# Cell setup: slot and spill matmuls of the per-cell table build reorganised into wide accumulations plus a later spreading step through SBUF

A Trainium2 kernel in raw Bass, reviewed for correctness before it was run.

## The reference

~~~python
import numpy as np
import jax
import jax.numpy as jnp
def _softmax(x, axis=-1):
    return jax.nn.softmax(x, axis=axis)
def _gelu(x):
    return jax.nn.gelu(x, approximate=True)
def _silu(x):
    return jax.nn.silu(x)
def _sigmoid(x):
    return jax.nn.sigmoid(x)
def _layernorm(x, axis=-1, eps=1e-05):
    m = jnp.mean(x, axis=axis, keepdims=True)
    v = jnp.var(x, axis=axis, keepdims=True)
    return (x - m) / jnp.sqrt(v + eps)
def _scatter_add(tgt, idx, src, axis=0):
    return tgt.at[idx].add(src)
def _segment_sum(src, seg, n):
    return jax.ops.segment_sum(src, seg, n)
kernel_name = 'mk_gnn_preln_d4_gnn_r8_df3647'
def setup_inputs(seed: int=0):
    np.random.seed(seed)
    _w = jnp.asarray
    def _rec_inputs():
        import jax
        import jax.numpy as jnp
        _gk = jax.random.key(seed)
        x = -0.000202 + 1 * jax.random.normal(jax.random.fold_in(_gk, 1), (12500, 64), jnp.float32)
        src = jax.random.randint(jax.random.fold_in(_gk, 2), (200000,), 0, 12500, jnp.int32)
        dst = jnp.minimum((12500 * jax.random.uniform(jax.random.fold_in(_gk, 3), (200000,)) ** 2.0).astype(jnp.int32), 99999)
        _o = jnp.argsort(dst, stable=True)
        src = src[_o]
        dst = dst[_o]
        edge_attr_64 = -8.16379e-05 + 0.999858 * jax.random.normal(jax.random.fold_in(_gk, 12), (200000, 64), jnp.float32)
        edge_attr_8 = 0.000398945 + 1.00003 * jax.random.normal(jax.random.fold_in(_gk, 13), (200000, 8), jnp.float32)
        return (x, src, dst, edge_attr_64, edge_attr_8)
    x, src, dst, edge_attr_64, edge_attr_8 = _rec_inputs()
    def _L0_gnn_setup():
        import jax, jax.numpy as jnp
        import numpy as np
        BN_EPS = 1e-05
        def _batchnorm(x, gamma, beta):
            m = jnp.mean(x, axis=0)
            v = jnp.var(x, axis=0)
            return (x - m) * jax.lax.rsqrt(v + BN_EPS) * gamma + beta
        N, E, D = (12500, 200000, 64)
        key = jax.random.key(seed)
        ks = jax.random.split(key, 6)
        return {'node_feats': jax.random.normal(ks[0], (N, D), dtype=jnp.float32), 'edge_feats': jax.random.normal(ks[1], (E, D), dtype=jnp.float32), 'src': jax.random.randint(ks[2], (E,), 0, N, dtype=jnp.int32), 'dst': jax.random.randint(ks[3], (E,), 0, N, dtype=jnp.int32), 'eps': jnp.zeros((1,), dtype=jnp.float32), 'W1': jax.random.normal(ks[4], (D, 2 * D), dtype=jnp.float32) * (1.0 / np.sqrt(D)), 'b1': jnp.zeros((2 * D,), dtype=jnp.float32), 'gamma1': jnp.ones((2 * D,), dtype=jnp.float32), 'beta1': jnp.zeros((2 * D,), dtype=jnp.float32), 'W2': jax.random.normal(ks[5], (2 * D, D), dtype=jnp.float32) * (1.0 / np.sqrt(2 * D)), 'b2': jnp.zeros((D,), dtype=jnp.float32), 'gamma2': jnp.ones((D,), dtype=jnp.float32), 'beta2': jnp.zeros((D,), dtype=jnp.float32)}
    _L0_gnn_all = _L0_gnn_setup()
    _L0_gnn_in = {k: v for k, v in _L0_gnn_all.items() if k in ('eps', 'W1', 'b1', 'gamma1', 'beta1', 'W2', 'b2', 'gamma2', 'beta2')}
    del _L0_gnn_all
    def _L1_gnn_setup():
        import jax, jax.numpy as jnp
        import numpy as np
        N_NODES = 6250
        E_EDGES = 100000
        IN_F = 64
        OUT_F = 64
        EDGE_F = 8
        key = jax.random.key(seed)
        ks = jax.random.split(key, 6)
        x = jax.random.normal(ks[0], (N_NODES, IN_F), dtype=jnp.float32)
        edge_index = jax.random.randint(ks[1], (2, E_EDGES), 0, N_NODES, dtype=jnp.int64)
        edge_attr = jax.random.normal(ks[2], (E_EDGES, EDGE_F), dtype=jnp.float32)
        fan_in1 = 2 * IN_F + EDGE_F
        W1 = jax.random.normal(ks[3], (fan_in1, OUT_F), dtype=jnp.float32) / np.sqrt(fan_in1)
        b1 = jnp.zeros((OUT_F,), dtype=jnp.float32)
        W2 = jax.random.normal(ks[4], (OUT_F, OUT_F), dtype=jnp.float32) / np.sqrt(OUT_F)
        b2 = jnp.zeros((OUT_F,), dtype=jnp.float32)
        return {'x': x, 'edge_index': edge_index, 'edge_attr': edge_attr, 'W1': W1, 'b1': b1, 'W2': W2, 'b2': b2}
    _L1_gnn_all = _L1_gnn_setup()
    _L1_gnn_in = {k: v for k, v in _L1_gnn_all.items() if k in ('W1', 'b1', 'W2', 'b2')}
    del _L1_gnn_all
    def _L2_gnn_setup():
        import jax, jax.numpy as jnp
        import numpy as np
        N_NODES = 12500
        N_EDGES = 200000
        D = 64
        def _sage_layer(h, src, dst, W_self, W_neigh, b, n_nodes):
            msg = h[src]
            agg = jax.ops.segment_sum(msg, dst, num_segments=n_nodes)
            deg = jax.ops.segment_sum(jnp.ones((src.shape[0], 1), h.dtype), dst, num_segments=n_nodes)
            h_neigh = agg / jnp.maximum(deg, 1.0)
            return h @ W_self + h_neigh @ W_neigh + b
        key = jax.random.key(seed)
        ks = jax.random.split(key, 9)
        x = jax.random.normal(ks[0], (N_NODES, D), dtype=jnp.float32)
        src = jax.random.randint(ks[1], (N_EDGES,), 0, N_NODES, dtype=jnp.int64)
        dst = jax.random.randint(ks[2], (N_EDGES,), 0, N_NODES, dtype=jnp.int64)
        s = 1.0 / np.sqrt(D)
        W_self1 = jax.random.normal(ks[3], (D, D), dtype=jnp.float32) * s
        W_neigh1 = jax.random.normal(ks[4], (D, D), dtype=jnp.float32) * s
        b1 = jnp.zeros((D,), dtype=jnp.float32)
        W_self2 = jax.random.normal(ks[5], (D, D), dtype=jnp.float32) * s
        W_neigh2 = jax.random.normal(ks[6], (D, D), dtype=jnp.float32) * s
        b2 = jnp.zeros((D,), dtype=jnp.float32)
        return {'x': x, 'src': src, 'dst': dst, 'W_self1': W_self1, 'W_neigh1': W_neigh1, 'b1': b1, 'W_self2': W_self2, 'W_neigh2': W_neigh2, 'b2': b2}
    _L2_gnn_all = _L2_gnn_setup()
    _L2_gnn_in = {k: v for k, v in _L2_gnn_all.items() if k in ('W_self1', 'W_neigh1', 'b1', 'W_self2', 'W_neigh2', 'b2')}
    del _L2_gnn_all
    def _L3_gnn_setup():
        import jax, jax.numpy as jnp
        import numpy as np
        N_NODES = 6250
        N_EDGES = 100000
        D = 64
        key = jax.random.key(seed)
        k1, k2, k3 = jax.random.split(key, 3)
        x = jax.random.normal(k1, (N_NODES, D), dtype=jnp.float32)
        edge_index = jax.random.randint(k2, (2, N_EDGES), 0, N_NODES, dtype=jnp.int64)
        W = jax.random.normal(k3, (D, D), dtype=jnp.float32) * (1.0 / np.sqrt(D))
        b = jnp.zeros((D,), dtype=jnp.float32)
        return {'x': x, 'edge_index': edge_index, 'W': W, 'b': b}
    _L3_gnn_all = _L3_gnn_setup()
    _L3_gnn_in = {k: v for k, v in _L3_gnn_all.items() if k in ('W', 'b')}
    del _L3_gnn_all
    return {'x': x, 'src': src, 'dst': dst, 'edge_attr_64': edge_attr_64, 'edge_attr_8': edge_attr_8, 'L0_gnn_eps': _L0_gnn_in['eps'], 'L0_gnn_W1': _L0_gnn_in['W1'], 'L0_gnn_b1': _L0_gnn_in['b1'], 'L0_gnn_gamma1': _L0_gnn_in['gamma1'], 'L0_gnn_beta1': _L0_gnn_in['beta1'], 'L0_gnn_W2': _L0_gnn_in['W2'], 'L0_gnn_b2': _L0_gnn_in['b2'], 'L0_gnn_gamma2': _L0_gnn_in['gamma2'], 'L0_gnn_beta2': _L0_gnn_in['beta2'], 'L1_gnn_W1': _L1_gnn_in['W1'], 'L1_gnn_b1': _L1_gnn_in['b1'], 'L1_gnn_W2': _L1_gnn_in['W2'], 'L1_gnn_b2': _L1_gnn_in['b2'], 'L2_gnn_W_self1': _L2_gnn_in['W_self1'], 'L2_gnn_W_neigh1': _L2_gnn_in['W_neigh1'], 'L2_gnn_b1': _L2_gnn_in['b1'], 'L2_gnn_W_self2': _L2_gnn_in['W_self2'], 'L2_gnn_W_neigh2': _L2_gnn_in['W_neigh2'], 'L2_gnn_b2': _L2_gnn_in['b2'], 'L3_gnn_W': _L3_gnn_in['W'], 'L3_gnn_b': _L3_gnn_in['b']}
def reference(x, src, dst, edge_attr_64, edge_attr_8, L0_gnn_eps, L0_gnn_W1, L0_gnn_b1, L0_gnn_gamma1, L0_gnn_beta1, L0_gnn_W2, L0_gnn_b2, L0_gnn_gamma2, L0_gnn_beta2, L1_gnn_W1, L1_gnn_b1, L1_gnn_W2, L1_gnn_b2, L2_gnn_W_self1, L2_gnn_W_neigh1, L2_gnn_b1, L2_gnn_W_self2, L2_gnn_W_neigh2, L2_gnn_b2, L3_gnn_W, L3_gnn_b):
    import jax
    import jax.numpy as jnp
    def _L0_gnn_ref(node_feats, edge_feats, src, dst, eps, W1, b1, gamma1, beta1, W2, b2, gamma2, beta2):
        import jax, jax.numpy as jnp
        import numpy as np
        BN_EPS = 1e-05
        def _batchnorm(x, gamma, beta):
            m = jnp.mean(x, axis=0)
            v = jnp.var(x, axis=0)
            return (x - m) * jax.lax.rsqrt(v + BN_EPS) * gamma + beta
        N = node_feats.shape[0]
        msg = node_feats[src] + edge_feats
        agg_sum = jax.ops.segment_sum(msg, dst, num_segments=N)
        deg = jax.ops.segment_sum(jnp.ones((src.shape[0],), dtype=node_feats.dtype), dst, num_segments=N)
        agg_mean = agg_sum / jnp.maximum(deg, 1.0)[:, None]
        h = (1.0 + eps[0]) * node_feats + agg_mean
        h = jax.nn.relu(_batchnorm(h @ W1 + b1, gamma1, beta1))
        h = jax.nn.relu(_batchnorm(h @ W2 + b2, gamma2, beta2))
        return h
    def _L1_gnn_ref(x, edge_index, edge_attr, W1, b1, W2, b2):
        import jax, jax.numpy as jnp
        import numpy as np
        N_NODES = 6250
        E_EDGES = 100000
        IN_F = 64
        OUT_F = 64
        EDGE_F = 8
        src, dst = (edge_index[0], edge_index[1])
        msg_input = jnp.concatenate([x[src], x[dst], edge_attr], axis=1)
        h = jax.nn.relu(msg_input @ W1 + b1)
        msg = h @ W2 + b2
        out = jax.ops.segment_sum(msg, dst, num_segments=x.shape[0])
        return out
    def _L2_gnn_ref(x, src, dst, W_self1, W_neigh1, b1, W_self2, W_neigh2, b2):
        import jax, jax.numpy as jnp
        import numpy as np
        N_NODES = 12500
        N_EDGES = 200000
        D = 64
        def _sage_layer(h, src, dst, W_self, W_neigh, b, n_nodes):
            msg = h[src]
            agg = jax.ops.segment_sum(msg, dst, num_segments=n_nodes)
            deg = jax.ops.segment_sum(jnp.ones((src.shape[0], 1), h.dtype), dst, num_segments=n_nodes)
            h_neigh = agg / jnp.maximum(deg, 1.0)
            return h @ W_self + h_neigh @ W_neigh + b
        n = x.shape[0]
        h = _sage_layer(x, src, dst, W_self1, W_neigh1, b1, n)
        h = _sage_layer(h, src, dst, W_self2, W_neigh2, b2, n)
        return h
    def _L3_gnn_ref(x, edge_index, W, b):
        import jax, jax.numpy as jnp
        import numpy as np
        N_NODES = 6250
        N_EDGES = 100000
        D = 64
        N = x.shape[0]
        E = edge_index.shape[1]
        dtype = x.dtype
        loop = jnp.arange(N, dtype=edge_index.dtype)
        row = jnp.concatenate([edge_index[0], loop])
        col = jnp.concatenate([edge_index[1], loop])
        ew = jnp.ones((E + N,), dtype=dtype)
        deg = jax.ops.segment_sum(ew, col, num_segments=N)
        dinv = jnp.where(deg > 0, jax.lax.rsqrt(deg), jnp.zeros_like(deg))
        norm = dinv[row] * ew * dinv[col]
        h = x @ W
        msg = norm[:, None] * h[row]
        agg = jax.ops.segment_sum(msg, col, num_segments=N)
        identity = x
        out = jax.nn.relu(agg + b) + identity
        return out
    edge_index = jnp.stack([src, dst])
    h = jnp.maximum(_layernorm(x, axis=-1), 0.0)
    x = x + _L0_gnn_ref(h, edge_attr_64, src, dst, L0_gnn_eps, L0_gnn_W1, L0_gnn_b1, L0_gnn_gamma1, L0_gnn_beta1, L0_gnn_W2, L0_gnn_b2, L0_gnn_gamma2, L0_gnn_beta2)
    h = jnp.maximum(_layernorm(x, axis=-1), 0.0)
    x = x + _L1_gnn_ref(h, edge_index, edge_attr_8, L1_gnn_W1, L1_gnn_b1, L1_gnn_W2, L1_gnn_b2)
    h = jnp.maximum(_layernorm(x, axis=-1), 0.0)
    x = x + _L2_gnn_ref(h, src, dst, L2_gnn_W_self1, L2_gnn_W_neigh1, L2_gnn_b1, L2_gnn_W_self2, L2_gnn_W_neigh2, L2_gnn_b2)
    h = jnp.maximum(_layernorm(x, axis=-1), 0.0)
    x = x + _L3_gnn_ref(h, edge_index, L3_gnn_W, L3_gnn_b)
    return x
_drawn_inputs = setup_inputs
def setup_inputs(seed=0):
    import zlib
    import numpy as np
    out = dict(_drawn_inputs(seed))
    spreads = {'L0_gnn_b1': (0.0, 0.8),
     'L0_gnn_gamma1': (1.0, 0.2),
     'L0_gnn_beta1': (0.0, 0.1),
     'L0_gnn_b2': (0.0, 0.8),
     'L0_gnn_gamma2': (1.0, 0.2),
     'L0_gnn_beta2': (0.0, 0.1),
     'L1_gnn_b1': (0.0, 0.1),
     'L1_gnn_b2': (0.0, 0.1),
     'L2_gnn_b1': (0.0, 0.706),
     'L2_gnn_b2': (0.0, 0.8),
     'L3_gnn_b': (0.0, 0.8)}
    factors = {}
    for name, (base, spread) in spreads.items():
        noise = np.random.default_rng([zlib.crc32(name.encode()), seed]).standard_normal(out[name].shape)
        drawn = base * np.exp(spread * noise) if base else spread * noise
        out[name] = jnp.asarray(drawn.astype(out[name].dtype))
    for name, factor in factors.items():
        out[name] = (out[name] * factor).astype(out[name].dtype)
    return out
~~~

## The kernel before

This version passed the check below.

Parts that the change does not touch are left out, as marked.

~~~python
from contextlib import ExitStack
import numpy as np
import concourse.bass as bass
import concourse.mybir as mybir
F32 = mybir.dt.float32
BF16 = mybir.dt.bfloat16
FP8 = mybir.dt.float8e4
I16 = mybir.dt.int16
I32 = mybir.dt.int32
ALU = mybir.AluOpType
ACT = mybir.ActivationFunctionType
AX = mybir.AxisListType
P = 128
NODES, EDGES, D = 12500, 200000, 64
WINDOWS = -(-NODES // P)
TILES = 8
GROUP = P * TILES
GROUPS = -(-EDGES // GROUP)
SLOTS = 4
ROUNDS = GROUPS // SLOTS
CHUNKS = 7
CW = WINDOWS // CHUNKS
PAIRS = CW // 2
CC = CW * D
HALF = GROUPS // 2
SCHED = 4
COUNTS = (1 << 24) - 1
EDGE_F = 8
PAIR = 2 * D
PARTS = 3
PAIR_END = WINDOWS + 2
ATTR_PIECE = EDGE_F * GROUPS * GROUP // P // ROUNDS
EPS = 1e-5
CELL_TILES = 21
CELL_EDGES = P * CELL_TILES
CELL_STEP = 2
SPILL_AHEAD = 6
CELLS = -(-EDGES // CELL_EDGES)
CAP = 32
SLOT_TILES = 25
SLOTS_OF = SLOT_TILES + 1
PAGES = 4 * SLOT_TILES
PICK = 4
BANK_TILES = 5
CELL_ROW = WINDOWS * CAP // 4
PAIR_ROW = SLOT_TILES * P // 2 + P
AT_PAST = 4 * CELLS + 8
SPILL_WORDS = CELLS * 3 * D // 2
MARK = 4096.0
ARENA = 16500
STAT = 500
STATS = CW * P // STAT
MM = 448
# ... lines 54 to 60 left out
def build(nc, a):
    ctx = ExitStack()
    with ctx:
        def sb(name, shape, dt=F32):
            return ctx.enter_context(nc.sbuf_tensor(name, shape, dt))
        def sem(name):
            return ctx.enter_context(nc.semaphore(name))
# ... lines 68 to 123 left out
        ps_all = ctx.enter_context(nc.psum_tensor("ps_all", [P, 4096], F32))
# ... lines 125 to 129 left out
        table = nc.dram_tensor("table", (P * WINDOWS, D), F32, kind="Internal").ap()
        table_b = nc.dram_tensor("table_b", (P * WINDOWS, PARTS * D), BF16, kind="Internal").ap()
        x_d = nc.dram_tensor("x_d", (P, WINDOWS, D), F32, kind="Internal").ap()
        cells_d = nc.dram_tensor("cells_d", (CELLS, P, CELL_ROW), F32, kind="Internal").ap()
        lows_d = nc.dram_tensor("lows_d", (CELLS, WINDOWS * CAP), BF16, kind="Internal").ap()
        pairs_d = nc.dram_tensor("pairs_d", (CELLS, P, PAIR_ROW), F32, kind="Internal").ap()
        past_d = nc.dram_tensor("past_d", (2, P, CELLS * CELL_TILES), F32, kind="Internal").ap()
        attr_d = nc.dram_tensor("attr_d", (PARTS, EDGE_F, GROUPS, GROUP), BF16, kind="Internal").ap()
        sched_d = nc.dram_tensor("sched_d", (GROUPS * SCHED,), I32, kind="Internal").ap()
# ... lines 139 to 164 left out
        def setup():
# ... lines 166 to 202 left out
            with nc.Block() as block:
# ... lines 204 to 221 left out
                def _(act):
                    act.wait_ge(s_load, 16 * len(loads))
                    nc.scalar.copy(w_l1p[:, 0, :], w_l1e[:, :]).then_inc(s_w_act, 1)
                    act.wait_ge(s_w_dve, 1)
                    nc.scalar.copy(w_l1p[:, 1, :], w_l1e[:, :]).then_inc(s_w_act, 1)
                @block.gpsimd
                def _(pool):
# ... lines 229 to 280 left out
                def _(pe):
# ... lines 282 to 285 left out
                    nc.tensor.matmul(ps_sum[0:HALF, 0, 1:2], ones[0:HALF, 0:HALF], count[:, 0:1], start=False,
                                     stop=True).then_inc(s_prefix, 1)
        def prepare_table(norm, parts_of, stored, keep=False):
            half = WINDOWS // 2
            both = [slice(b * half, (b + 1) * half) for b in range(2)]
# ... lines 291 to 300 left out
            with nc.Block() as block:
# ... lines 302 to 328 left out
                def _(act):
# ... lines 330 to 337 left out
                    if n_parts:
                        for b, w in enumerate(both):
                            if norm:
                                act.wait_ge(s_dve, dve0 + n_begin + 4 + 2 * (b + 1))
                            nc.scalar.copy(split[:, w, 0, :], parts_of[:, w, :]).then_inc(s_act, 1)
                        for b, w in enumerate(both):
                            act.wait_ge(s_dve, dve0 + n_norm + b + 1)
                            nc.scalar.copy(split[:, w, 1, :], agg[:, w, 0:D]).then_inc(s_act, 1)
                @block.gpsimd
                def _(pool):
# ... lines 348 to 365 left out
        def edge_pass(tag, kind):
# ... lines 367 to 378 left out
            def attr_copies(act, g0, r):
                if r == 0:
                    hold(act, s_attr_out, g0 * (16 // SLOTS) + 16)
                    hold(act, s_attr_in, g0 * (16 // SLOTS) + 16)
                    nc.scalar.copy(attr_parts[:, 0, :], attr_rest).then_inc(s_attr_act, 2)
                if r == 1:
                    hold(act, s_attr_dve, g0 + 2)
                    nc.scalar.copy(attr_parts[:, 1, :], attr_rest).then_inc(s_attr_act, 2)
                if r == 3:
                    hold(act, s_attr_dve, g0 + 4)
# ... lines 389 to 447 left out
            with nc.Block() as block:
# ... lines 449 to 478 left out
                def _(act):
# ... lines 480 to 482 left out
                    def parts(g0, r, _):
                        if features and there(g0, r, 0):
                            attr_copies(act, g0, r)
                        if there(g0, r, 2):
                            slot = (r + 2) % SLOTS
                            act.wait_ge(s_rest, g0 + (r + 3))
                            nc.scalar.copy(value[slot][:, :, 1, 0:D], rows_f[:, slot, :, :]).then_inc(s_mid, 1)
                        if there(g0, r, 3):
                            slot = (r + 3) % SLOTS
# ... lines 492 to 496 left out
                            else:
                                nc.scalar.copy(value[slot][:, :, 0, 0:D], v).then_inc(s_high, 1)
                    over_groups(act, parts, 3)
                    if features:
                        act.wait_ge(s_attr_out, 16 * (ROUNDS + 1))
                @block.vector
                def _(dve):
# ... lines 504 to 512 left out
                    def build(k, g, w, signal, placed, count):
                        place = place_of[:, k if signal is s_hot else 2, :]
                        nc.vector.tensor_scalar(place, dst[:, bass.ds(g * TILES, TILES)], first[:, bass.ds(w, 1)], None,
                                                ALU.subtract).then_inc(placed, 1 if signal is s_hot else 2)
                        reach(dve, placed, count)
                        for j in range(TILES):
# ... lines 519 to 580 left out
                def _(pe):
# ... lines 582 to 596 left out
                    def hidden(g0, r, of):
# ... lines 598 to 605 left out
                        with pe.Fori(low, end, 2) as w:
                            for b in range(2):
                                reach(pe, s_hot_t, offset + w + b)
                                for i in range(PARTS):
                                    for j in range(TILES):
                                        last = nc.tensor.matmul(
                                            ps_hid[:, r % 2, j * D:(j + 1) * D], onehot_t[b][:, j, :],
                                            split[:, bass.ds(w + b, 1), i, :].rearrange("p o d -> p (o d)"),
                                            start=False, stop=True, skip_group_check=True)
                                last.then_inc(s_dest, 1)
                    def body(g0, r, of):
                        if there(g0, r, 0):
                            segment(g0, r, of)
                        if mlp and there(g0, r, 4):
                            hidden(g0, r, of)
                    over_groups(pe, body, 4 if mlp else 0, (0, 8 if mlp else 4))
        def over_cells(eng, body, before=0, after=0, step=CELL_STEP):
            full = CELLS // step
            for g in range(-before, step):
# ... lines 625 to 630 left out
        def within(it, r, k, step):
            return not isinstance(it, int) or 0 <= it * step + r + k < CELLS
        def cells_setup():
            step = 4
            s_load, s_const, s_wide = sem("s_c_load"), sem("s_c_const"), sem("s_c_wide")
            e = CELLS * CELL_TILES
            csrc, cdst, page, past = (wide[:, i * e:(i + 1) * e] for i in range(4))
# ... lines 638 to 641 left out
            scratch_f = agg_flat[:, e * 2:e * 3]
            spilled = agg_flat[:, e * 3:e * 3 + CELLS * 4]
            most = agg_flat[:, e * 3 + CELLS * 4:e * 3 + CELLS * 5]
            nat = wide[0:CELLS, 4 * e:4 * e + CELL_EDGES].bitcast(I32)
# ... lines 646 to 648 left out
            own = agg_flat[:, e * 4 + 16:e * 4 + 16 + CELLS]
            assert e * 4 + 16 + CELLS <= PAIR_END * (D + 1) and 4 * e + CELL_EDGES <= WINDOWS * P
            upper_b, rank_b, ones_b, same_b = (turned[:, i // 2, i % 2 * (P // 2):(i % 2 + 1) * (P // 2)].bitcast(BF16)
                                               for i in range(4))
            upper_f, ones_f = (turned[:, i, P:2 * P] for i in range(2))
            at = [0]
            def room(n):
                at[0] += n
                return arena[:, at[0] - n:at[0]]
            cell_of = [room(CELL_TILES * PAGES // 2).bitcast(BF16).rearrange("p (t w) -> p t w", w=PAGES)
                       for _ in range(4)]
            top, rank, spot = (room(CELL_TILES) for _ in range(3))
            over_cap = [room(CELL_TILES).bitcast(BF16)[:, 0:CELL_TILES] for _ in range(2)]
            rank_hot = room(CELL_TILES * CAP // 2).bitcast(BF16).rearrange("p (t r) -> p t r", r=CAP)
            slots = [room(CELL_TILES * CAP * 3 // 2).bitcast(BF16).rearrange("p (t v r) -> p t v r", v=3, r=CAP)
                     for _ in range(2)]
            spot_low, spot_high, spot_int = room(CELL_TILES), room(CELL_TILES), room(CELL_TILES).bitcast(I32)
            low_hot = [room(CELL_TILES * CAP // 2).bitcast(BF16).rearrange("p (t r) -> p t r", r=CAP) for _ in range(2)]
            high_hot = room(CELL_TILES * 2).bitcast(BF16).rearrange("p (t j) -> p t j", j=4)
            spot_of = [room(CELL_TILES * 8).bitcast(BF16).rearrange("p (t j v) -> p t j v", j=4, v=4) for _ in range(2)]
            sums = [room(4 * PAGES // 2 + CELL_TILES).bitcast(BF16) for _ in range(2)]
            lows = [room(CAP // 2).bitcast(BF16)[0:WINDOWS, :] for _ in range(2)]
            low_rows = [room(WINDOWS * CAP // 2).bitcast(BF16) for _ in range(2)]
            rows = [room(CELL_ROW) for _ in range(4)]
            assert at[0] <= ARENA
            ps_rank = ps_all[:, 0:2560].rearrange("p (b n) -> p b n", n=512)
            ps_sums = ps_all[:, 2560:2560 + 4 * PAGES + CELL_TILES]
            ps_low, ps_slot = ps_all[0:WINDOWS, 3072:3072 + CAP], ps_all[:, 3584:3584 + SLOT_TILES + 4]
            at_over = 4 * PAGES
            def rank_tiles(lo, hi):
                b = lo // BANK_TILES
                lo, hi = lo - b * BANK_TILES, hi - b * BANK_TILES
                return ps_rank[:, b, lo * PAGES:hi * PAGES].rearrange("p (t w) -> p t w", w=PAGES)[:, :, 0:WINDOWS]
            with nc.Block() as block:
                @block.sync
                def _(sp):
                    sp.dma_start(csrc, a["cell_src"]).then_inc(s_load, 16)
                    sp.dma_start(cdst, a["cell_dst"]).then_inc(s_load, 16)
                    sp.dma_start(nat, a["cell_dst_nat"]).then_inc(s_load, 16)
                @block.gpsimd
                def _(pool):
                    link = linker(pool, s_const)
                    link(nc.gpsimd.memset(upper_f, 1.0))
                    link(nc.gpsimd.memset(ones_f, 1.0))
                    link(nc.gpsimd.memset(ones_b, 1.0))
                    link(nc.gpsimd.affine_select(out=upper_f, in_=upper_f, compare_op=ALU.is_gt, fill=0.0,
                                                 base=0, pattern=[[1, P]], channel_multiplier=-1))
                    link(nc.gpsimd.tensor_copy(upper_b, upper_f))
                    link(nc.gpsimd.tensor_copy(same_b, ident[:, :]))
                @block.vector
                def _(dve):
                    link = linker(dve, s_wide)
                    dve.wait_ge(s_load, 48)
                    link(nc.vector.tensor_scalar(next_id[:, :], node_id[:, 0:1], 1.0, None, ALU.add))
                    link(nc.vector.tensor_scalar(scratch, csrc, 7, None, ALU.logical_shift_right))
                    link(nc.vector.tensor_copy(page, scratch))
                    link(nc.vector.tensor_copy(values[:, :, 3], page))
                    link(nc.vector.tensor_scalar(scratch, csrc, P - 1, None, ALU.bitwise_and))
                    link(nc.vector.tensor_scalar(values[:, :, 0], scratch, 1.0, None, ALU.add))
                    link(nc.vector.tensor_scalar(past, csrc, 1.0, None, ALU.add))
                    link(nc.vector.tensor_scalar(scratch, cdst, P - 1, None, ALU.bitwise_and))
                    link(nc.vector.tensor_scalar(values[:, :, 1], scratch, 1.0, None, ALU.add))
                    link(nc.vector.tensor_scalar(scratch, cdst, 7, None, ALU.logical_shift_right))
                    link(nc.vector.tensor_scalar(values[:, :, 2], scratch, float(P), None, ALU.mult))
                    link(nc.vector.tensor_copy(scratch_f, cdst))
                    dve.wait_ge(s_const, 6)
                    link(nc.vector.scalar_tensor_tensor(out=rank_b, in0=ident[:, :], scalar=MARK, in1=upper_f,
                                                        op0=ALU.mult, op1=ALU.add))
                    link(nc.vector.tensor_reduce(low, nat, AX.X, ALU.min))
                    link(nc.vector.tensor_reduce(high, nat, AX.X, ALU.max))
                    link(nc.vector.tensor_scalar(low, low, 7, None, ALU.logical_shift_right))
                    link(nc.vector.tensor_scalar(high, high, 7, None, ALU.logical_shift_right))
                    link(nc.vector.tensor_copy(columns[:, 0:1], low))
                    link(nc.vector.tensor_scalar(columns[:, 1:2], high, 1.0, None, ALU.add))
                    link(nc.vector.tensor_tensor(high, high, low, ALU.subtract))
                    link(nc.vector.tensor_copy(extra[:, 0:1], high))
                    link(nc.vector.tensor_scalar(high, high, 1, 1, ALU.logical_shift_right, ALU.logical_shift_left))
                    link(nc.vector.tensor_copy(extra[:, 1:2], high))
            s_target = sem("s_c_target")
            s_cell, s_sums, s_summed, s_prefix, s_top, s_over, s_rank, s_rank_hot, s_slots = (sem(f"s_c_{n}") for n in (
                "cell", "sums", "summed", "prefix", "top", "over", "rank", "rank_hot", "slots"))
            s_spot, s_spot_int, s_spot_hot, s_mats, s_lows, s_row, s_hot = (sem(f"s_c_{n}") for n in (
                "spot", "spot_int", "spot_hot", "mats", "lows", "row", "hot"))
            s_lows_out, s_out = sem("s_c_lows_out"), [sem(f"s_c_out{k}") for k in range(4)]
            s_low_rows = [sem(f"s_c_low_rows{k}") for k in range(2)]
            with nc.Block() as block:
                @block.vector
                def _(dve):
                    def spill_slots(it, r):
                        g0 = it * step
                        here = bass.ds((g0 + r) * CELL_TILES, CELL_TILES)
                        hold(dve, s_summed, g0 + (r + 2))
                        nc.vector.scalar_tensor_tensor(
                            out=spot, in0=sums[(r + 1) % 2][:, at_over:at_over + CELL_TILES], scalar=1.0,
                            in1=over_cap[r % 2], op0=ALU.add, op1=ALU.mult).then_inc(s_spot, 1)
                        hold(dve, s_spot, (g0 + r) * 4 + 1)
                        nc.vector.tensor_scalar(spot_int, spot, 1.0, None, ALU.subtract).then_inc(s_spot_int, 1)
                        nc.vector.scalar_tensor_tensor(out=past[:, here], in0=spot, scalar=float(P), in1=past[:, here],
                                                       op0=ALU.is_gt, op1=ALU.mult)
                        hold(dve, s_spot_int, (g0 + r) * 2 + 1)
                        nc.vector.tensor_scalar(spot_int, spot_int, CAP - 1, None, ALU.bitwise_and).then_inc(s_spot_int, 1)
                        hold(dve, s_spot_int, (g0 + r) * 2 + 2)
                        nc.vector.tensor_copy(spot_low, spot_int).then_inc(s_spot, 1)
                        hold(dve, s_spot, (g0 + r) * 4 + 2)
                        nc.vector.scalar_tensor_tensor(out=spot_high, in0=spot, scalar=1.0, in1=spot_low,
                                                       op0=ALU.subtract, op1=ALU.subtract).then_inc(s_spot, 1)
                        if within(it, r, -2, step):
                            hold(dve, s_mats, g0 + (r - 1))
                        nc.vector.tensor_tensor(
                            low_hot[r % 2], lanes[:, 0:CAP].unsqueeze(1).to_broadcast([P, CELL_TILES, CAP]),
                            over(spot_low, CAP), ALU.is_equal)
                        hold(dve, s_spot, (g0 + r) * 4 + 3)
                        nc.vector.tensor_tensor(
                            high_hot, lanes[:, 0:P].rearrange("p (j r) -> p r j", r=CAP)[:, 0:1, :].to_broadcast(
                                [P, CELL_TILES, 4]), over(spot_high, 4), ALU.is_equal).then_inc(s_spot, 1)
                        hold(dve, s_spot, (g0 + r) * 4 + 4)
                        nc.vector.tensor_tensor(
                            spot_of[r % 2], high_hot.unsqueeze(3).to_broadcast([P, CELL_TILES, 4, 4]),
                            values[:, here, :].unsqueeze(2).to_broadcast([P, CELL_TILES, 4, 4]),
                            ALU.mult).then_inc(s_spot_hot, 1)
                    def body(it, r):
                        g0 = it * step
                        if within(it, r, 0, step):
# ... lines 772 to 774 left out
                            nc.vector.tensor_reduce(
                                top[:, 0:whole * BANK_TILES].rearrange("p (b t) -> p b t", b=whole),
                                ps_rank[:, 0:whole, 0:BANK_TILES * PAGES].rearrange(
                                    "p b (t w) -> p b t w", w=PAGES)[:, :, :, 0:WINDOWS], AX.X, ALU.max).then_inc(s_top, 1)
                            nc.vector.tensor_reduce(top[:, whole * BANK_TILES:], rank_tiles(whole * BANK_TILES, CELL_TILES),
                                                    AX.X, ALU.max).then_inc(s_top, 1)
                            hold(dve, s_top, (g0 + r) * 2 + 2)
                            if within(it, r, -2, step):
                                hold(dve, s_spot_hot, g0 + (r - 1))
                            nc.vector.tensor_scalar(over_cap[r % 2], top, MARK + CAP, None, ALU.is_ge).then_inc(s_over, 1)
                            nc.vector.tensor_scalar(rank, top, MARK, None, ALU.subtract).then_inc(s_rank, 1)
                            hold(dve, s_rank, g0 + (r + 1))
                            hold(dve, s_slots, g0 + r)
                            nc.vector.tensor_tensor(
                                rank_hot, lanes[:, 0:CAP].unsqueeze(1).to_broadcast([P, CELL_TILES, CAP]),
                                over(rank, CAP), ALU.is_equal).then_inc(s_rank_hot, 1)
                            hold(dve, s_rank_hot, g0 + (r + 1))
                            if within(it, r, -2, step):
# ... lines 793 to 797 left out
                        if within(it, r, 2, step):
                            if within(it, r, -2, step):
                                hold(dve, s_mats, g0 + (r - 1))
                            nc.vector.tensor_tensor(
                                cell_of[(r + 2) % 4], lanes[:, 0:PAGES].unsqueeze(1).to_broadcast([P, CELL_TILES, PAGES]),
                                over(page[:, bass.ds((g0 + (r + 2)) * CELL_TILES, CELL_TILES)], PAGES),
                                ALU.is_equal).then_inc(s_cell, 1)
                        if within(it, r, 0, step):
                            spill_slots(it, r)
                        if within(it, r, -2, step):
# ... lines 808 to 811 left out
                            nc.vector.tensor_scalar(rows[k].bitcast(FP8), low_rows[r % 2], next_id[:, :], None,
                                                    ALU.is_equal, saturate=False).then_inc(s_hot, 1)
                    over_cells(dve, body, 2, 2, step)
                @block.tensor
                def _(pe):
                    def body(it, r):
                        g0 = it * step
                        if within(it, r, 0, step):
# ... lines 820 to 822 left out
                            to = ps_sums[:, at_over:at_over + CELL_TILES]
                            last = nc.tensor.matmul(to, upper_b, now, start=True, stop=False, skip_group_check=True)
                            for t in range(CELL_TILES - 1):
                                last = nc.tensor.matmul(
                                    to[:, t + 1:], ones_b, now[:, t:t + 1].to_broadcast([P, CELL_TILES - 1 - t]),
                                    start=False, stop=True, skip_group_check=True)
                            if not within(it, r, 1, step):
                                last.then_inc(s_sums, 1)
                        if within(it, r, 1, step):
                            cells = cell_of[(r + 1) % 4]
                            hold(pe, s_cell, g0 + (r + 2))
                            for b in range(4):
                                for t in range(b * BANK_TILES, (b + 1) * BANK_TILES):
                                    last = nc.tensor.matmul(
                                        ps_sums[:, b * PAGES:(b + 1) * PAGES], same_b, cells[:, t, :],
                                        start=(t == 0 and not within(it, r, 0, step)), stop=True, skip_group_check=True)
                            last.then_inc(s_sums, 1)
                            if within(it, r, 0, step):
                                hold(pe, s_top, (g0 + r) * 2 + 2)
                            for t in range(CELL_TILES):
                                nc.tensor.matmul(rank_tiles(t, t + 1), rank_b, cells[:, t:t + 1, 0:WINDOWS],
                                                 start=(t % BANK_TILES == 0), stop=False, skip_group_check=True)
                            for t in range(CELL_TILES - 1):
                                end = min((t // BANK_TILES + 1) * BANK_TILES, CELL_TILES)
                                if t + 1 < end:
                                    nc.tensor.matmul(rank_tiles(t + 1, end), ones_b,
                                                     cells[:, t:t + 1, 0:WINDOWS].to_broadcast([P, end - t - 1, WINDOWS]),
                                                     start=False, stop=True, skip_group_check=True)
                            hold(pe, s_summed, g0 + (r + 2))
                            before = sums[(r + 1) % 2]
                            for b in range(4):
                                for lo in range((b + 1) * BANK_TILES, CELL_TILES, BANK_TILES):
                                    end = min(lo + BANK_TILES, CELL_TILES)
                                    last = nc.tensor.matmul(
                                        rank_tiles(lo, end), ones_b,
                                        before[:, b * PAGES:b * PAGES + WINDOWS].unsqueeze(1).to_broadcast(
                                            [P, end - lo, WINDOWS]), start=False, stop=True, skip_group_check=True)
                            last.then_inc(s_prefix, 1)
                        if within(it, r, -1, step):
                            k, cells = (r - 1) % 2, cell_of[(r - 1) % 4]
                            hold(pe, s_slots, g0 + r)
                            hold(pe, s_spot_hot, g0 + r)
                            if within(it, r, -2, step):
                                hold(pe, s_row, g0 + (r - 1))
                            for t in range(CELL_TILES):
                                nc.tensor.matmul(ps_low, cells[:, t, 0:WINDOWS], slots[k][:, t, 0, :],
                                                 start=(t == 0), stop=(t == CELL_TILES - 1))
                            for t in range(CELL_TILES):
                                for v in (1, 2):
                                    for j in range(4):
                                        nc.tensor.matmul(
                                            ps_slot[j * CAP:(j + 1) * CAP, 0:SLOT_TILES], slots[k][:, t, v, :],
                                            cells[:, t, :].rearrange("p (q j) -> p j q", j=4)[:, j, :],
                                            start=(t == 0 and v == 1), stop=True, skip_group_check=True)
                            for t in range(CELL_TILES):
                                for j in range(4):
                                    last = nc.tensor.matmul(
                                        ps_slot[j * CAP:(j + 1) * CAP, SLOT_TILES:SLOT_TILES + 4], low_hot[k][:, t, :],
                                        spot_of[k][:, t, j, :], start=False, stop=True, skip_group_check=True)
                            last.then_inc(s_mats, 1)
                    over_cells(pe, body, 1, 1, step)
                @block.scalar
                def _(act):
                    def body(it, r):
                        g0 = it * step
                        if within(it, r, 0, step) or within(it, r, 1, step):
                            hold(act, s_sums, g0 + (r + 2))
                            lo = 0 if within(it, r, 1, step) else at_over
                            hi = at_over + CELL_TILES if within(it, r, 0, step) else at_over
                            if within(it, r, -1, step):
                                hold(act, s_prefix, g0 + r)
                            if within(it, r, -2, step):
                                hold(act, s_spot, (g0 + r) * 4 - 4)
                            nc.scalar.copy(sums[(r + 1) % 2][:, lo:hi], ps_sums[:, lo:hi]).then_inc(s_summed, 1)
                        if not within(it, r, -1, step):
                            return
                        hold(act, s_mats, g0 + r)
                        if within(it, r, -3, step):
                            hold(act, s_lows_out, (g0 + r) * 16 - 32)
                        nc.scalar.copy(lows[(r - 1) % 2], ps_low).then_inc(s_lows, 1)
                        nc.scalar.copy(slot_dst[:, bass.ds((g0 + (r - 1)) * SLOTS_OF, SLOT_TILES)], ps_slot[:, 0:SLOT_TILES])
                        nc.scalar.copy(spilled[:, bass.ds((g0 + (r - 1)) * 4, 4)], ps_slot[:, SLOT_TILES:SLOT_TILES + 4]).then_inc(
                            s_row, 1)
                    over_cells(act, body, 1, 1, step)
                @block.sync
                def _(sp):
                    sp.dma_start(past_d[1:2, :, :].rearrange("o p e -> p (o e)"), scratch_f).then_inc(s_target, 16)
                    def body(it, r):
                        g0 = it * step
                        if within(it, r, 0, step):
                            hold(sp, s_lows, g0 + (r + 1))
                            sp.dma_start(lows_d[bass.ds(g0 + r, 1), :].rearrange("o (w r) -> w (o r)", r=CAP),
                                         lows[r % 2]).then_inc(s_lows_out, 16)
                            hold(sp, s_lows_out, (g0 + (r + 1)) * 16)
                            if within(it, r, -2, step):
                                hold(sp, s_hot, g0 + (r - 1))
                            sp.dma_start(low_rows[r % 2], lows_d[bass.ds(g0 + r, 1), :].to_broadcast(
                                [P, WINDOWS * CAP])).then_inc(s_low_rows[r % 2], 16)
                        if within(it, r, -2, step):
                            hold(sp, s_hot, g0 + (r - 1))
                            sp.dma_start(cells_d[bass.ds(g0 + (r - 2), 1), :, :].rearrange("o p n -> p (o n)"),
                                         rows[(r - 2) % 4]).then_inc(s_out[(r - 2) % 4], 16)
                    over_cells(sp, body, 0, 2, step)
                    for k in range(4):
                        sp.wait_ge(s_out[k], 16 * len(range(k, CELLS, 4)))
                    sp.wait_ge(s_target, 16)
            s_words, s_columns, s_shown = sem("s_c_words"), sem("s_c_columns"), sem("s_c_shown")
            n = CELLS
            ps_before, ps_words = ps_all[0:n, 0:2], ps_all[0:1, 512:512 + (SCHED + 1) * P]
            with nc.Block() as block:
                @block.tensor
# ... lines 934 to 944 left out
                def _(dve):
# ... lines 946 to 956 left out
                    link(nc.vector.tensor_copy(sched[:, AT_PAST + n:AT_PAST + n + 1], most[0:1, 0:1]))
                    of = spilled.rearrange("p (g v) -> p v g", v=4)
                    link(nc.vector.tensor_tensor(slot_dst.rearrange("p (g s) -> p s g", s=SLOTS_OF)[:, SLOT_TILES, :],
                                                 of[:, 1, :], of[:, 2, :], ALU.add))
                    link(nc.vector.scalar_tensor_tensor(out=own, in0=of[:, 0, :], scalar=float(WINDOWS), in1=of[:, 3, :],
# ... lines 962 to 967 left out
        cell_sems = []
        def cell_pass(start=None, bring=False, make=True):
            names = ("gathered", "evicted", "done", "place", "place_more", "hot", "hot_more", "sum", "sum_more", "add_more", "add",
                     "ones", "clear", "rest_dve", "rest_pe", "rest_own", "landed0", "landed1", "kept0", "kept1", "brought0", "brought1", "spilled", "past_in")
# ... lines 972 to 977 left out
            at = [SPILL_WORDS - WINDOWS * D]
            def room(n):
                at[0] += n
                return arena[:, at[0] - n:at[0]]
# ... lines 982 to 1042 left out
            with nc.Block() as block:
# ... lines 1044 to 1084 left out
                def _(act):
                    for _ in range(2):
                        act.sem_inc(s_evicted, 1)
                    def body(it, r):
                        g0 = it * CELL_STEP
                        for c in range(n_pick):
                            hold(act, s_gathered, (g0 + r) * n_pick + (c + 1))
                            of = ps_pick[(r + c) % 2][:, :, 0:PARTS * D]
                            if c < n_pick - 1:
                                nc.scalar.copy(picked[r % 2][:, c * PICK:(c + 1) * PICK, :], of).then_inc(s_evicted, 1)
                            else:
                                nc.scalar.copy(picked[r % 2][0:2 * CAP, SLOT_TILES - 1, :],
                                               of[0:2 * CAP, 0, :]).then_inc(s_evicted, 1)
                    over_cells(act, body)
                @block.vector
                def _(dve):
# ... lines 1101 to 1103 left out
                    for k in range(2):
                        dve.sem_inc(s_kept[k], 16)
                        nc.vector.memset(picked[k][2 * CAP:P, SLOT_TILES - 1, :], 0.0).then_inc(s_clear, 1)
                    if start is None:
                        nc.vector.memset(agg[:, :, :], 0.0).then_inc(s_add, 1)
# ... lines 1109 to 1212 left out
            def past_pass():
# ... lines 1214 to 1228 left out
                with nc.Block() as block:
# ... lines 1230 to 1272 left out
                    def _(pe):
# ... lines 1274 to 1278 left out
                        def past_slots(g, low, end):
                            def pick(w, begin):
                                asked()
                                nc.tensor.matmul(ps_rest, rest_hot, split[:, w, :, :].rearrange("p o i d -> p (o i d)"),
                                                 start=begin, stop=True, skip_group_check=True).then_inc(s_rest_pe, 1)
                            with pe.Fori(0, CELL_TILES):
                                asked()
# ... lines 1286 to 1313 left out
        def node_stage(weights, width, prepare, prepare_links, finish, finish_links):
# ... lines 1315 to 1320 left out
            with nc.Block() as block:
# ... lines 1322 to 1342 left out
                def _(act):
                    def step(c, k):
                        act.wait_ge(s_ps, c + (ps0 + 1))
                        nc.scalar.copy(turned[:, k, :], ps_parts[k][:, 0:PAIRS * P]).then_inc(s_turned, 1)
                    in_pairs(act, step, CHUNKS)
                @block.tensor
# ... lines 1349 to 1405 left out
        def gin_nodes():
# ... lines 1407 to 1411 left out
            with nc.Block() as block:
# ... lines 1413 to 1459 left out
                def _(act):
                    act.sem_inc(s_y, 1)
                    act.sem_inc(s_y, 1)
                    def copy(c, k):
                        act.wait_ge(s_ps, c + 1)
                        nc.scalar.copy(turned[:, k, :], ps_parts[k][:, 0:n_turn]).then_inc(s_turned, 1)
                    def take(c):
                        for b in range(2):
# ... lines 1468 to 1647 left out
def kernel(**inputs):
# ... lines 1649 to 1681 left out
    aps = {n[3:]: nc.dram_tensor(n, v.shape, mybir.dt.from_np(v.dtype), kind="ExternalInput").ap()
           for n, v in arrays.items()}
    aps["out"] = nc.dram_tensor("out_x", (P, WINDOWS, D), F32, kind="ExternalOutput").ap()
# ... lines 1685 to 1688 left out
~~~

## The change

For each cell, the tensor engine used to issue eight small slot matmuls and four small spill matmuls per tile, each aimed at its own 32-partition quadrant. The new version accumulates one wide product per tile for the slots (`ps_cells`) and one for the spills (`ps_spots`), next to `ps_low` in the same PSUM bank. ScalarE copies both to bf16, and one step later eight matmuls spread them over the four quadrants of `ps_slot`, with `both_b` adding the low and high parts of the destination. The pipeline grows by one stage, with semaphores `s_taken` and `s_spread` for the hand-over.

~~~diff
--- before.py
+++ after.py
@@ -669,12 +669,14 @@
             sums = [room(4 * PAGES // 2 + CELL_TILES).bitcast(BF16) for _ in range(2)]
             lows = [room(CAP // 2).bitcast(BF16)[0:WINDOWS, :] for _ in range(2)]
             low_rows = [room(WINDOWS * CAP // 2).bitcast(BF16) for _ in range(2)]
             rows = [room(CELL_ROW) for _ in range(4)]
+            cells_b, spots_b, both_b = (room(n).bitcast(BF16) for n in (PAGES // 2, 8, CAP // 2))
             assert at[0] <= ARENA
             ps_rank = ps_all[:, 0:2560].rearrange("p (b n) -> p b n", n=512)
             ps_sums = ps_all[:, 2560:2560 + 4 * PAGES + CELL_TILES]
             ps_low, ps_slot = ps_all[0:WINDOWS, 3072:3072 + CAP], ps_all[:, 3584:3584 + SLOT_TILES + 4]
+            ps_cells, ps_spots = ps_all[0:2 * CAP, 3072 + CAP:3072 + CAP + PAGES], ps_all[0:CAP, 3328:3328 + 16]
             at_over = 4 * PAGES
             def rank_tiles(lo, hi):
                 b = lo // BANK_TILES
                 lo, hi = lo - b * BANK_TILES, hi - b * BANK_TILES
@@ -713,8 +715,10 @@
                     link(nc.vector.tensor_copy(scratch_f, cdst))
                     dve.wait_ge(s_const, 6)
                     link(nc.vector.scalar_tensor_tensor(out=rank_b, in0=ident[:, :], scalar=MARK, in1=upper_f,
                                                         op0=ALU.mult, op1=ALU.add))
+                    link(nc.vector.tensor_tensor(both_b[0:2 * CAP, :], same_b[0:2 * CAP, 0:CAP], same_b[0:2 * CAP, CAP:2 * CAP],
+                                                 ALU.add))
                     link(nc.vector.tensor_reduce(low, nat, AX.X, ALU.min))
                     link(nc.vector.tensor_reduce(high, nat, AX.X, ALU.max))
                     link(nc.vector.tensor_scalar(low, low, 7, None, ALU.logical_shift_right))
                     link(nc.vector.tensor_scalar(high, high, 7, None, ALU.logical_shift_right))
@@ -726,10 +730,10 @@
                     link(nc.vector.tensor_copy(extra[:, 1:2], high))
             s_target = sem("s_c_target")
             s_cell, s_sums, s_summed, s_prefix, s_top, s_over, s_rank, s_rank_hot, s_slots = (sem(f"s_c_{n}") for n in (
                 "cell", "sums", "summed", "prefix", "top", "over", "rank", "rank_hot", "slots"))
-            s_spot, s_spot_int, s_spot_hot, s_mats, s_lows, s_row, s_hot = (sem(f"s_c_{n}") for n in (
-                "spot", "spot_int", "spot_hot", "mats", "lows", "row", "hot"))
+            s_spot, s_spot_int, s_spot_hot, s_mats, s_lows, s_row, s_hot, s_taken, s_spread = (sem(f"s_c_{n}") for n in (
+                "spot", "spot_int", "spot_hot", "mats", "lows", "row", "hot", "taken", "spread"))
             s_lows_out, s_out = sem("s_c_lows_out"), [sem(f"s_c_out{k}") for k in range(4)]
             s_low_rows = [sem(f"s_c_low_rows{k}") for k in range(2)]
             with nc.Block() as block:
                 @block.vector
@@ -857,31 +861,37 @@
                                         rank_tiles(lo, end), ones_b,
                                         before[:, b * PAGES:b * PAGES + WINDOWS].unsqueeze(1).to_broadcast(
                                             [P, end - lo, WINDOWS]), start=False, stop=True, skip_group_check=True)
                             last.then_inc(s_prefix, 1)
+                        if within(it, r, -2, step):
+                            hold(pe, s_taken, g0 + (r - 1))
+                            if within(it, r, -3, step):
+                                hold(pe, s_row, g0 + (r - 2))
+                            for j in range(4):
+                                nc.tensor.matmul(ps_slot[j * CAP:(j + 1) * CAP, 0:SLOT_TILES], both_b[0:2 * CAP, :],
+                                                 cells_b[0:2 * CAP, :].rearrange("p (q j) -> p j q", j=4)[:, j, :],
+                                                 start=True, stop=True, skip_group_check=True)
+                            for j in range(4):
+                                last = nc.tensor.matmul(ps_slot[j * CAP:(j + 1) * CAP, SLOT_TILES:SLOT_TILES + 4],
+                                                        same_b[0:CAP, 0:CAP], spots_b[0:CAP, j * 4:(j + 1) * 4],
+                                                        start=False, stop=True, skip_group_check=True)
+                            last.then_inc(s_spread, 1)
                         if within(it, r, -1, step):
                             k, cells = (r - 1) % 2, cell_of[(r - 1) % 4]
                             hold(pe, s_slots, g0 + r)
                             hold(pe, s_spot_hot, g0 + r)
-                            if within(it, r, -2, step):
-                                hold(pe, s_row, g0 + (r - 1))
                             for t in range(CELL_TILES):
                                 nc.tensor.matmul(ps_low, cells[:, t, 0:WINDOWS], slots[k][:, t, 0, :],
-                                                 start=(t == 0), stop=(t == CELL_TILES - 1))
+                                                 start=(t == 0), stop=True, skip_group_check=True)
                             for t in range(CELL_TILES):
-                                for v in (1, 2):
-                                    for j in range(4):
-                                        nc.tensor.matmul(
-                                            ps_slot[j * CAP:(j + 1) * CAP, 0:SLOT_TILES], slots[k][:, t, v, :],
-                                            cells[:, t, :].rearrange("p (q j) -> p j q", j=4)[:, j, :],
-                                            start=(t == 0 and v == 1), stop=True, skip_group_check=True)
+                                nc.tensor.matmul(ps_cells, slots[k][:, t, 1:3, :].rearrange("p v r -> p (v r)"),
+                                                 cells[:, t, :], start=False, stop=True, skip_group_check=True)
                             for t in range(CELL_TILES):
-                                for j in range(4):
-                                    last = nc.tensor.matmul(
-                                        ps_slot[j * CAP:(j + 1) * CAP, SLOT_TILES:SLOT_TILES + 4], low_hot[k][:, t, :],
-                                        spot_of[k][:, t, j, :], start=False, stop=True, skip_group_check=True)
+                                last = nc.tensor.matmul(ps_spots, low_hot[k][:, t, :],
+                                                        spot_of[k][:, t, :, :].rearrange("p j v -> p (j v)"),
+                                                        start=False, stop=True, skip_group_check=True)
                             last.then_inc(s_mats, 1)
-                    over_cells(pe, body, 1, 1, step)
+                    over_cells(pe, body, 1, 2, step)
                 @block.scalar
                 def _(act):
                     def body(it, r):
                         g0 = it * step
@@ -893,18 +903,21 @@
                                 hold(act, s_prefix, g0 + r)
                             if within(it, r, -2, step):
                                 hold(act, s_spot, (g0 + r) * 4 - 4)
                             nc.scalar.copy(sums[(r + 1) % 2][:, lo:hi], ps_sums[:, lo:hi]).then_inc(s_summed, 1)
-                        if not within(it, r, -1, step):
-                            return
-                        hold(act, s_mats, g0 + r)
-                        if within(it, r, -3, step):
-                            hold(act, s_lows_out, (g0 + r) * 16 - 32)
-                        nc.scalar.copy(lows[(r - 1) % 2], ps_low).then_inc(s_lows, 1)
-                        nc.scalar.copy(slot_dst[:, bass.ds((g0 + (r - 1)) * SLOTS_OF, SLOT_TILES)], ps_slot[:, 0:SLOT_TILES])
-                        nc.scalar.copy(spilled[:, bass.ds((g0 + (r - 1)) * 4, 4)], ps_slot[:, SLOT_TILES:SLOT_TILES + 4]).then_inc(
-                            s_row, 1)
-                    over_cells(act, body, 1, 1, step)
+                        if within(it, r, -2, step):
+                            hold(act, s_spread, g0 + (r - 1))
+                            nc.scalar.copy(slot_dst[:, bass.ds((g0 + (r - 2)) * SLOTS_OF, SLOT_TILES)], ps_slot[:, 0:SLOT_TILES])
+                            nc.scalar.copy(spilled[:, bass.ds((g0 + (r - 2)) * 4, 4)],
+                                           ps_slot[:, SLOT_TILES:SLOT_TILES + 4]).then_inc(s_row, 1)
+                        if within(it, r, -1, step):
+                            hold(act, s_mats, g0 + r)
+                            if within(it, r, -3, step):
+                                hold(act, s_lows_out, (g0 + r) * 16 - 32)
+                            nc.scalar.copy(lows[(r - 1) % 2], ps_low).then_inc(s_lows, 1)
+                            nc.scalar.copy(cells_b[0:2 * CAP, :], ps_cells)
+                            nc.scalar.copy(spots_b[0:CAP, :], ps_spots).then_inc(s_taken, 1)
+                    over_cells(act, body, 1, 2, step)
                 @block.sync
                 def _(sp):
                     sp.dma_start(past_d[1:2, :, :].rearrange("o p e -> p (o e)"), scratch_f).then_inc(s_target, 16)
                     def body(it, r):
~~~

## The check

The check is the build for the chip, then a run in the instruction-level simulator with its race detector on. The run must end, and the outputs must be finite and agree with the reference within bounds. The ways it can end:

A. it passes
B. a data race: two accesses to the same memory (SBUF, PSUM or DRAM) that nothing orders, a PSUM bank conflict among them
C. a semaphore race: a wait that different increments can meet, or an increment or clear that is not ordered with a wait and can change what the wait sees
D. deadlock or hang: instructions wait on each other for ever, whether the build finds the cycle, the simulator stops, or the run times out
E. NaN or inf turns up in an output or on the way
F. wrong values: finite, but they differ from the reference by more than the check allows
G. a read of memory that was never written or still holds another tile's data, or an access out of bounds
H. the build refuses the kernel: no space, an operand or instruction that the hardware rules do not allow, or a check of the builder such as low-precision accumulation
I. the chip stops the program with an error

## The review, before the run

Sizes: `CELLS` = 75, `CELL_TILES` = 21, `WINDOWS` = 98, `PAGES` = 100, `CAP` = 32, step 4. Below, g = g0 + r is the step. PE and ScalarE handle cell g-1 under `-1` and cell g-2 under `-2`.

**PSUM written bits.** Bank 6 (3072–3583) now holds `ps_low` (3072–3103), `ps_cells` (3104–3203) and `ps_spots` (3328–3343), all disjoint. Only the first `ps_low` matmul has `start=(t == 0)`. The Trainium skill's PSUM page says such a matmul clears the bits of the whole bank on every quadrant written. 98 rows reach all four quadrants, so the first `start=False` write to `ps_cells` or `ps_spots` overwrites and later ones add. The unchanged `ps_sums` code relies on the same bank-wide clear.
In bank 7 each quadrant j gets `start=True` on columns 0–24, then one `start=False` write on 25–28, which overwrites.

**Bank 6 reuse.** ScalarE reads it after `hold(act, s_mats, g0 + r)` and raises `s_taken` on its last copy. Before the mats of cell g-1, PE runs `hold(pe, s_taken, g0 + (r - 1))`, so cells 0..g-2 have been read. That replaces the removed `s_row` hold. At g = 1 there is no earlier reader.

**Bank 7 reuse.** PE writes cell g-2 after `hold(pe, s_row, g0 + (r - 2))`, so cells 0..g-3 have been copied out. ScalarE reads after `s_spread` ≥ g-1, which covers cells 0..g-2.

**`cells_b`, `spots_b` (single buffers).** ScalarE writes cell g-1 in step g, after waiting for `s_spread` ≥ g-1, so PE has finished reading cell g-2. PE reads after `s_taken`. The `cells_b` copy has no increment of its own and relies on ScalarE order before the `spots_b` copy. The old pair of `slot_dst` and `spilled` copies relied on that order for its PSUM reads, and DVE's `low_hot` write relies on the same in-order rule.

**Counts and ends.** `s_mats`, `s_taken`, `s_spread` and `s_row` each reach 75. `after=2` gives g = 75 (spread 73, mats 74) and g = 76 (spread 74), where PE waits for `s_taken` ≥ 75 and `s_row` ≥ 74. The old early `return` in ScalarE's body is gone, so the g = 76 copy still runs. In the dynamic loop, with `it` starting at 1 (`over_cells` is partly hidden), g-3 ≥ 1.

**Deadlock.** ScalarE in step g signals `s_summed` before it waits for `s_spread`. PE's spread in step g needs that `s_summed`, DVE's `s_over` and `s_top` for step g, its `s_cell` from step g-1, and ScalarE's step g-1. DVE's step g needs `s_summed` of step g and mats of cell g-2. No cycle appears.

**Values.** A page and rank pair has at most one edge per cell, so each `ps_cells` entry is a single value: 1..128, or a multiple of 128 up to 97·128. Both are exact in bf16. Keeping v = 1 and v = 2 on separate partitions is what makes the bf16 copy safe. `both_b` is two identity blocks summed, so their sum forms in fp32 PSUM. A spill spot also holds one edge.

**Layout.** `"p (q j) -> p j q"` picks page 4q+j as before. `"p j v -> p (j v)"` matches `spots_b[0:CAP, j * 4:(j + 1) * 4]`. `[:, t, 1:3, :]` is 64 contiguous elements.

**Space and setup.** The arena sum is 14516 + 50 + 8 + 16 = 14590 ≤ 16500. `both_b` is written after `dve.wait_ge(s_const, 6)`, which covers `same_b`, and is read in the next block. Both its inputs start at partition 0. Everything PE reads of `cells_b` (64 rows) and `spots_b` (32 rows) is written.

**Least trusted.** The spread matmuls have 64- or 32-row operands with outputs at partitions 32j, a tile shape the old code shown did not use here. Operand starts are 0 and outputs sit on 32-partition boundaries, so they look legal. Two more semaphores should fit, but the total is not visible. A hidden use of `s_row` or a fixed count on `s_wide` cannot be excluded.

Chances: A 0.87, B 0.03, C 0.01, D 0.02, E 0.01, F 0.03, G 0.01, H 0.02, I 0.00.

Forecast: A

## The result

The version passed the check. It also gave the right result on a Trainium2 chip.

## Which parts matter

Each of these was run through the same check:

- the change without its part at lines 861 to 861 (from `if within(it, r, -1, step):`) of the kernel before: deadlocked ("DeadlockException: Deadlock detected! / simulate(): machine quiescent with 5 timeline(s) still parked — deadlock: /   core 0 I-16898: parked on SemWait { wait: SyncWait { sync_type: semaphore, id: 198, ant_name: Some("s_c_summed"), wait_mode: sem_ge_imm, wait_value: Some(5), wait_reg: None }, receive_overhead_ns: 11 }")
- the change without its part at lines 865 to 906 (from `if within(it, r, -2, step):`) of the kernel before: deadlocked ("DeadlockException: Deadlock detected! / simulate(): machine quiescent with 5 timeline(s) still parked — deadlock: /   core 0 I-16892: parked on SemWait { wait: SyncWait { sync_type: semaphore, id: 208, ant_name: Some("s_c_mats"), wait_mode: sem_ge_imm, wait_value: Some(2), wait_reg: None }, receive_overhead_ns: 11 }")

## Why

The version passed, and the result on the chip was right. Five places carried the risk.

**Written bits in bank 6.** `ps_low`, `ps_cells` and `ps_spots` share columns 3072–3583, and only `start=(t == 0)` on `ps_low` clears anything. The Trainium skill's PSUM page says that such a matmul clears the bits of the whole bank on each quadrant that it writes, but leaves the data. `ps_low` has 98 rows, so it touches all four quadrants. Its loop stands before the other two, so the first `start=False` write of each cell to `ps_cells` and to `ps_spots` overwrites.

In bank 7, each quadrant gets its `start=True` write to columns 0–24 before the `start=False` write to columns 25–28.

**Reuse of banks 6 and 7.** Bank 6 was guarded by the removed `s_row` hold. It is now guarded by `hold(pe, s_taken, g0 + (r - 1))`, which stands earlier in the same PE body than the mats, and which ScalarE's last copy out of bank 6 satisfies. Bank 7 is guarded by `hold(pe, s_row, g0 + (r - 2))`. While ScalarE copies `ps_slot` out of bank 7, PE may run the mats into bank 6, with no wait between them. The different banks make that legal. Placing `ps_cells` in `ps_slot`'s bank would have let the two meet (not run).

**The single buffers `cells_b` and `spots_b`.** ScalarE waits with `hold(act, s_spread, g0 + (r - 1))` before its copies further down overwrite what PE has just read.

**Numbers.** A slot holds one edge at most. Its values are 1..128, or multiples of 128 up to 97·128, and both kinds are exact in bf16. The two parts of the destination stay on separate partitions until `both_b` adds them in fp32. Adding them before the bf16 copy could have rounded them (not run).

**The two runs with a part left out** show that each wait of the hand-over hangs when the side that raises its semaphore is missing. They do not test leaving out a wait.

- *Without the spread block on PE,* nothing raises `s_spread`. Let g be `g0 + r`, starting at -1. ScalarE first waits for `s_spread` at g = 2. In its body the `s_summed` copy stands earlier, so that count has reached 4 (g = -1, 0, 1, 2). The copy that would make it 5 is in step 3, after the stuck wait in code order. At g = 3 both PE and DVE wait for `s_summed` ≥ 5, which is the value in the message.
- *With the old mats and the old ScalarE body,* the spread block stays but nothing raises `s_taken`. PE stops at g = 2 on `hold(pe, s_taken, ...)`, which comes before the mats of that step. `s_mats` therefore stays at 1. ScalarE at g = 2 and DVE at g = 3 both wait for 2, again the value printed.

Neither message names the engine, so which of the two candidates it shows is open.

**The tail.** PE and ScalarE now run with `after=2`. Without the extra step, or with the old early `return`, cell 74 would never reach `slot_dst` (not run).

The evidence does not settle which of the untested slips the check would catch.

## On a chip

The Trainium skill's PSUM page says that the chip does not guard the written bits, and that a wrong clear gives wrong numbers with no error, so a simulator pass rests on its model of those bits matching the silicon. Here the chip also gave the right result, which supports that for what was run there. Nothing shown says how many chip runs there were or how much timing they covered.

## The review in hindsight

The forecast was right. The step that decided it was the trade of holds on bank 6: "That replaces the removed `s_row` hold." It counted which cells `s_taken` ≥ g-1 covers, and found the same order for `ps_slot`, `cells_b` and `spots_b`. The bank-wide clear by the 98-row `ps_low` closed the other large risk.

Its deadlock paragraph is borne out by the runs. It said that ScalarE "signals `s_summed` before it waits for `s_spread`". With the spread block removed, the count stops one short of the value that the parked waiter needs.

Two small gaps did no harm. The review did not say that ScalarE's reads of bank 7 may overlap PE's mats, and that separate banks are what makes this safe. It also passed over the change of `ps_low` from `stop=(t == CELL_TILES - 1)` to `stop=True, skip_group_check=True`. Its least-trusted place, the 64- and 32-row spread matmuls, proved legal.

## What to carry to other kernels

When a change adds a pipeline stage between two engines, match each wait to its increment in both directions and count the values step by step. Here, leaving out either side of the hand-over stopped the machine within the first few steps. When several accumulators share one PSUM bank, find every matmul that clears its bits, and check that each accumulator has its own columns in every quadrant that it shares with another, that its quadrants are cleared before its first write, and that they are not cleared again while it is still adding. When a wait is removed, name the new wait that protects the same buffer.
